# A change to a kernel

A Trainium2 kernel in raw Bass. Each change is traced through the code before it is run; then its result is given, and at the end why.

## The inputs

From the reference program:

~~~python
kernel_name = 'mk_gnn_resnorm_d2_gnn_r8_b397a4'
~~~

The reference program's inputs, by name, type and shape:

~~~text
x: float32 [2500, 256]
src: int32 [80000]
dst: int32 [80000]
edge_attr_64: float32 [80000, 64]
edge_type_8: int32 [80000]
L0_gnn_basis: float32 [4, 256, 256]
L0_gnn_comp: float32 [8, 4]
L0_gnn_loop_weight: float32 [256, 256]
L0_gnn_bias_param: float32 [256]
L1_gnn_W1: float32 [320, 256]
L1_gnn_b1: float32 [256]
L1_gnn_W2: float32 [256, 256]
L1_gnn_b2: float32 [256]
L1_gnn_Wg: float32 [320, 256]
L1_gnn_bg: float32 [256]
L1_gnn_gamma: float32 [256]
L1_gnn_beta: float32 [256]
~~~

## The kernel

This version passes the check below. Parts that the changes do not touch are left out, as marked.

~~~python
from contextlib import ExitStack
import concourse.bass as bass
from concourse import mybir
F32 = mybir.dt.float32
F32R = mybir.dt.float32r
I32 = mybir.dt.int32
ALU = mybir.AluOpType
ACT = mybir.ActivationFunctionType
# ... lines 9 to 14 stand in the diff
def build(nc, x, xT, src, dst, etype, edge_T, basis, comp, loop_w, bias0,
          W1, b1, W2, b2, Wg, bg, gamma, beta, out):
    N, D = x.shape
    G = src.shape[0]
    TILES = G * GROUP
    DE = edge_T.shape[0]
    NB, NR = basis.shape[0], comp.shape[0]
    C = D // P
    NT = N // NODE_TILE
    PAIRS = G // 2
    NWIN = 2 * -(-N // (2 * WIN))
    NPAD = NWIN * WIN
    KB = C * NB
    assert G % 2 == 1 and NT * NODE_TILE == N and NT % 2 == 0 and 2 * DE == P and KB == 8
    GE = GROUP * P
    h_table = nc.dram_tensor("node_table", [N, 2 * D], F32, kind="Internal").ap()
    x1_dram = nc.dram_tensor("x1_rows", [N, D], F32, kind="Internal").ap()
    ctx = ExitStack()
    with ctx:
        def sb(name, shape, dt=F32):
            return ctx.enter_context(nc.sbuf_tensor(name, shape, dt))
        def sem(name):
            return ctx.enter_context(nc.semaphore(name))
        bank = [ctx.enter_context(nc.psum_tensor(f"bank{i}", [P, 512], F32)) for i in range(8)]
        ident = sb("ident", [P, P])
        iota = sb("iota", [P, NPAD])
        ones_r = sb("ones_r", [64, P], F32R)
# ... lines 42 to 48 stand in the diff
        base_row = sb("base_row", [1, P], I32)
        span_f = sb("span_f", [1, 2])
        span_i = sb("span_i", [1, 2], I32)
        basis_sb = sb("basis_sb", [P, KB, D])
        loop_sb = sb("loop_sb", [P, C, D])
# ... lines 54 to 61 left out
        w2 = sb("w2", [P, C, D])
        w2_hi = sb("w2_hi", [P, C, D], F32R)
        w2_lo = sb("w2_lo", [P, C, D], F32R)
        b2_two = sb("b2_two", [64, D])
        b2_r = sb("b2_r", [64, D], F32R)
# ... lines 67 to 88 stand in the diff
            size = 1
            for n in shape:
                size *= n
            cuts.append(cuts[-1] + size)
            assert cuts[-1] <= 4 * GROUP * D
            return rows_flat[:, cuts[-2]:cuts[-1]]
        stage = cut(2, KB, NODE_TILE).rearrange("p (q k n) -> p q k n", q=2, k=KB)
        table_s = cut(2, 2 * D).rearrange("p (q n) -> p q n", q=2)
        y = cut(2, D).rearrange("p (q n) -> p q n", q=2)
        y2 = cut(2, D).rearrange("p (q n) -> p q n", q=2)
        x1_s = cut(2, D).rearrange("p (q n) -> p q n", q=2)
        x1T = cut(2, C, NODE_TILE).rearrange("p (q c n) -> p q c n", q=2, c=C)
        xT_s = sb("xT_s", [P, 2, C, NODE_TILE])
        x_s = sb("x_s", [P, 2, D])
        stats = sb("stats", [P, 2, 6])
        mv = sb("mv", [P, 2, 2])
        std = sb("std", [P, 2, 1])
        rstd = sb("rstd", [P, 2, 1])
        eps = sb("eps", [P, 1])
        ident_set, iota_set, consts = sem("ident_set"), sem("iota_set"), sem("consts")
        edges_in, weights_in, b2_in = sem("edges_in"), sem("weights_in"), sem("b2_in")
        pool_zeroed, floats_ready, iota_ready = sem("pool_zeroed"), sem("floats_ready"), sem("iota_ready")
        ext_ready, ext_turned, ext2_ready, span_ready, wide_ready, plan_wide, widest_ready, plan_ready = (
# ... lines 112 to 119 stand in the diff
        hot0_ready, whot_ready, sum0_ready, sum0_added, layer0_summed = (
            sem("hot0_ready"), sem("whot_ready"), sem("sum0_ready"), sem("sum0_added"), sem("layer0_summed"))
        node_in = [sem(f"node_in{q}") for q in range(2)]
        staged, mixed, mix_used, y_ready, stats_ready, var_ready, std_ready, rstd_ready = (
            sem("staged"), sem("mixed"), sem("mix_used"), sem("y_ready"), sem("stats_ready"), sem("var_ready"),
            sem("std_ready"), sem("rstd_ready"))
        x1_ready, x1_turned, x1T_ready = sem("x1_ready"), sem("x1_turned"), sem("x1T_ready")
        table_mm, table_ready = sem("table_mm"), sem("table_ready")
        x1_out, table_out = [sem(f"x1_out{q}") for q in range(2)], [sem(f"table_out{q}") for q in range(2)]
# ... lines 129 to 141 stand in the diff
            sem(f"f_{s}") for s in ("sum", "stats", "var", "std", "rstd", "norm", "scaled", "shifted", "res"))
        out_ready, passed = sem("out_ready"), sem("passed")
# ... lines 144 to 156 stand in the diff
            with eng.Fori(1, NT // 2 - 1) as i:
                step(0, 2 * i, i)
                step(1, 2 * i + 1, i)
# ... lines 160 to 176 stand in the diff
                return None
            return 2 * i + (k - lag) // GROUP, ((k - lag) // GROUP) % 2
        def settle(eng):
            eng.sem_inc(passed, 1)
        def nodes(n):
            return bass.ds(n * NODE_TILE, NODE_TILE)
# ... lines 183 to 197 stand in the diff
            def node_tile(q, n, i):
                sp.wait_ge(x1_ready, n + 1)
                sp.dma_start(x1_dram[nodes(n), :], x1_s[0:NODE_TILE, q, :]).then_inc(x1_out[q], 16)
                if not (static(n) and n >= NT - 2):
                    sp.wait_ge(mixed, n + 1)
                    sp.wait_ge(mix_used, n + 1)
                    load_nodes(q, n + 2)
                sp.wait_ge(table_ready, n + 1)
                sp.dma_start(h_table[nodes(n), :], table_s[0:NODE_TILE, q, :]).then_inc(table_out[q], 16)
            load_nodes(0, 0)
            load_nodes(1, 1)
# ... lines 209 to 224 stand in the diff
                sp.dma_start(x_s[0:NODE_TILE, q, :], x1_dram[nodes(n), :]).then_inc(x1_in[q], 16)
            def out_tile(q, n, i):
                sp.wait_ge(out_ready, n + 1)
                sp.dma_start(out[nodes(n), :], x1_s[0:NODE_TILE, q, :]).then_inc(out_done[q], 16)
                if not (static(n) and n >= NT - 2):
                    load_x1(q, n + 2)
            sp.wait_ge(mix_used, NT)
            load_x1(0, 0)
            load_x1(1, 1)
            node_pairs(sp, out_tile)
            for q in range(2):
                sp.wait_ge(out_done[q], 16 * (NT // 2))
# ... lines 237 to 270 stand in the diff
                return v.rearrange("(o n) -> o n", o=1).to_broadcast([P, n])
            for to, at in [
                (basis_sb[:, 0:NB, :], basis[:, 0:P, :].rearrange("b p n -> p b n")),
                (basis_sb[:, NB:KB, :], basis[:, P:D, :].rearrange("b p n -> p b n")),
# ... lines 275 to 298 left out
            def node_tile(q, n, i):
                act.wait_ge(var_ready, n + 1)
                act.activation(std[0:NODE_TILE, q, :], mv[0:NODE_TILE, q, 1:2], ACT.Sqrt,
                               bias=eps[0:NODE_TILE, 0:1]).then_inc(std_ready, 1)
# ... lines 303 to 308 left out
                act.activation(x1T[:, q, :, :].rearrange("p c n -> p (c n)"), bank[2 + q][:, 0:C * NODE_TILE],
                               ACT.Copy).then_inc(x1T_ready, 1)
# ... lines 311 to 313 left out
            def split_hi(g, q, i):
                act.wait_ge(edge_in[q], 32 * (i + 1))
                if not (static(g) and g < 2):
# ... lines 317 to 336 stand in the diff
            def out_tile(q, n, i):
                for h in range(2):
                    act.wait_ge(f_var, 2 * n + 1 + h)
                    act.activation(std[0:NODE_TILE, q, :], mv[0:NODE_TILE, q, 1:2], ACT.Sqrt,
                                   bias=eps[0:NODE_TILE, 0:1]).then_inc(f_std, 1)
# ... lines 342 to 348 left out
        def _(pe):
            pe.wait_ge(ident_set, 1)
            pe.wait_ge(ext_ready, 2)
            for s in range(2):
                pe.transpose(bank[s][0:G, 0:P], ext[:, s, 0:G], ident[:, :]).then_inc(ext_turned, 1)
            pe.wait_ge(wide_ready, 2)
            for s in range(2):
# ... lines 356 to 379 stand in the diff
                    if first:
                        for w in range(2):
                            step(q, w, w, True)
                    with pe.Fori(1 if first else 0, windows // 2 - 1) as w:
                        for v in range(2):
# ... lines 385 to 391 stand in the diff
                layer0(NWIN)
            pe.wait_ge(weights_in, 16 * 15)
            def mix(q, n, i):
# ... lines 395 to 401 left out
                for c in range(C):
                    last = pe.matmul(bank[q][0:NODE_TILE, 0:D], xT_s[:, q, c, :], loop_sb[:, c, :],
                                     start=False, stop=(c == C - 1))
                last.then_inc(mixed, 1)
            def node_tile(q, n, i):
# ... lines 407 to 411 left out
                for c in range(C):
                    last = pe.transpose(bank[2 + q][:, c * NODE_TILE:(c + 1) * NODE_TILE],
                                        x1_s[0:NODE_TILE, q, c * P:(c + 1) * P], ident[0:NODE_TILE, 0:NODE_TILE])
                last.then_inc(x1_turned, 1)
# ... lines 416 to 418 left out
                for c in range(C):
                    last = pe.matmul(bank[4 + q][0:NODE_TILE, :], x1T[:, q, c, :], wx[:, c, :],
                                     start=(c == 0), stop=(c == C - 1))
                last.then_inc(table_mm, 1)
            mix(0, 0, 0)
# ... lines 424 to 448 stand in the diff
                        for c in range(C):
# ... lines 450 to 457 stand in the diff
                        to = bank[4 + two][:, 0:D]
# ... lines 459 to 484 stand in the diff
            with pe.Else():
                layer1(NWIN)
            def out_tile(q, n, i):
                pe.wait_ge(sum_staged, n + 1)
                if not (static(n) and n < 2):
                    pe.wait_ge(f_sum, n - 1)
                for c in range(C):
                    last = pe.transpose(bank[2 + q][0:NODE_TILE, c * P:(c + 1) * P], stage[:, q, c, :], ident[:, :])
                last.then_inc(sum_turned, 1)
            node_pairs(pe, out_tile)
        @block.vector
        def _(dve):
            dve.memset(zero[:, :], 0.0).then_inc(consts, 1)
            dve.memset(b2_two[:, :], 0.0).then_inc(consts, 1)
# ... lines 499 to 506 stand in the diff
            dve.tensor_reduce(ext[:, 0, 0:G], by_group, AX.X, ALU.min).then_inc(ext_ready, 1)
            dve.tensor_reduce(ext[:, 1, 0:G], by_group, AX.X, ALU.max).then_inc(ext_ready, 1)
            dve.wait_ge(ext_turned, 2)
            dve.tensor_reduce(ext2[0:G, 0:1], bank[0][0:G, 0:P], AX.X, ALU.min).then_inc(ext2_ready, 1)
            dve.tensor_reduce(ext2[0:G, 1:2], bank[1][0:G, 0:P], AX.X, ALU.max).then_inc(ext2_ready, 1)
            dve.wait_ge(ext2_ready, 2)
            dve.tensor_tensor(ext2[0:G, 2:3], ext2[0:G, 1:2], ext2[0:G, 0:1], ALU.subtract).then_inc(span_ready, 1)
            dve.wait_ge(span_ready, 1)
            dve.tensor_copy(ext_wide[0:G, 0, :], ext2[0:G, 0:1].to_broadcast([G, P])).then_inc(wide_ready, 1)
            dve.tensor_copy(ext_wide[0:G, 1, :], ext2[0:G, 2:3].to_broadcast([G, P])).then_inc(wide_ready, 1)
            dve.wait_ge(plan_wide, 2)
            dve.tensor_copy(base_row[0:1, 0:G], bank[2][0:1, 0:G]).then_inc(plan_ready, 1)
            dve.tensor_reduce(span_f[0:1, 0:1], bank[3][0:1, 0:G], AX.X, ALU.max).then_inc(widest_ready, 1)
# ... lines 520 to 526 stand in the diff
            widest = dve.value_load(span_i[0:1, 0:1], min_val=0, max_val=N)
            dve.wait_ge(sums_zero, KB + C)
# ... lines 529 to 538 stand in the diff
            def layer0(windows):
                def comp_of_edges(q, g):
                    dve.tensor_tensor(
                        type_hot[:, :, :],
                        typ_f[:, bass.ds(g * GROUP, GROUP)].rearrange("p (j o) -> p j o", o=1).to_broadcast([P, GROUP, NR]),
                        iota[:, 0:NR].rearrange("p (o r) -> p o r", o=1).to_broadcast([P, GROUP, NR]),
                        ALU.is_equal).then_inc(type_hot_ready, 1)
                    dve.wait_ge(type_hot_ready, g + 1)
                    shape = [P, GROUP, NB, NR]
                    dve.tensor_tensor(
                        comp_prod[:, :, :, :],
                        type_hot[:, :, :].rearrange("p j (o r) -> p j o r", o=1).to_broadcast(shape),
                        comp_T[:, :, :].rearrange("p (o b) r -> p o b r", o=1).to_broadcast(shape),
                        ALU.mult).then_inc(comp_prod_ready, 1)
                    dve.wait_ge(comp_prod_ready, g + 1)
# ... lines 554 to 560 stand in the diff
                    shape = [P, GROUP, NB, WIN]
                    dve.tensor_tensor(
                        whot[:, slot, :, :, :],
                        hot[:, slot, :, :].rearrange("p j (o w) -> p j o w", o=1).to_broadcast(shape),
                        comp_e[:, q, :, :].rearrange("p j (b o) -> p j b o", o=1).to_broadcast(shape),
                        ALU.mult).then_inc(whot_ready, 1)
                def add(slot, s, base):
                    dve.wait_ge(sum0_ready, s + 1)
                    if not (static(s) and s == 0):
                        dve.wait_ge(sum0_added, s)
                    to = sumT0[:, :, bass.ds(base, WIN)]
                    dve.tensor_tensor(to, to, bank[6 + slot][:, 0:KB * WIN].rearrange("p (k w) -> p k w", k=KB),
                                      ALU.add).then_inc(sum0_added, 1)
                def release_rows():
# ... lines 575 to 604 stand in the diff
                layer0(1)
            with dve.Else():
                layer0(NWIN)
# ... lines 608 to 610 left out
            dve.tensor_copy(w2_hi[:, :, :], w2[:, :, :]).then_inc(w_hi, 1)
            dve.tensor_copy(b2_r[:, :], b2_two[:, :]).then_inc(w_hi, 1)
            dve.wait_ge(w_hi, 3)
            dve.tensor_tensor(we_lo[:, :], we[:, :], we_hi[:, :].bitcast(F32), ALU.subtract).then_inc(split_w, 2)
            dve.tensor_tensor(w2_lo[:, :, :], w2[:, :, :], w2_hi[:, :, :].bitcast(F32), ALU.subtract).then_inc(split_w, 2)
            dve.tensor_tensor(b2_r[32:33, :], b2_two[32:33, :], b2_r[32:33, :].bitcast(F32),
                              ALU.subtract).then_inc(split_w, 2)
# ... lines 618 to 637 left out
            def node_tile(q, n, i):
# ... lines 639 to 647 left out
                dve.tensor_tensor(table_s[0:T, q, :], bank[4 + q][0:T, :], bx_bc[0:T, :], ALU.add).then_inc(table_ready, 1)
            mixed_rows(0, 0, 0)
            node_pairs(dve, node_tile)
            def split_lo(g, q):
                dve.wait_ge(edge_hi, g + 1)
                dve.tensor_tensor(edge_r[DE:P, q, :], edge_f[DE:P, q, :], edge_r[DE:P, q, :].bitcast(F32),
                                  ALU.subtract).then_inc(edge_split, 1)
            def layer1(windows):
                split_lo(0, 0)
# ... lines 657 to 712 stand in the diff
            with dve.If(widest < WIN):
                layer1(1)
            with dve.Else():
                layer1(NWIN)
            def out_tile(q, n, i):
                dve.wait_ge(sum_turned, n + 1)
                dve.wait_ge(x1_in[q], 16 * (i + 1))
                dve.tensor_tensor(y[0:T, q, :], bank[2 + q][0:T, 0:D], x_s[0:T, q, :], ALU.add).then_inc(f_sum, 1)
# ... lines 721 to 739 left out
def kernel(x, src, dst, edge_attr_64, edge_type_8, L0_gnn_basis, L0_gnn_comp, L0_gnn_loop_weight,
# ... lines 741 to 746 left out
    N, D = x.shape
# ... lines 748 to 755 left out
        "dst": laid(np.asarray(dst).reshape(tiles, P).T),
        "etype": laid(np.asarray(edge_type_8).reshape(tiles, P).T),
# ... lines 758 to 770 left out
~~~

## The check

Each version is built for the chip and then run in the instruction-level simulator with its race detector on. The run must end, and the outputs must be finite and agree with the reference within bounds. A version can fail by a data race, a semaphore race, a deadlock, NaN or inf, wrong values, a read of memory that it has not written, or a refusal by the build. The simulator fills memory that was never written with NaN and refuses most reads of bytes that still belong to an earlier tile.

## Change 1, to the kernel above

~~~diff
--- before.py
+++ after.py
@@ -9,6 +9,7 @@
 AX = mybir.AxisListType
 P = 128
 GROUP = 5
+RING0 = 4
 WIN = 32
 NODE_TILE = 125
 EPS = 1e-5
@@ -42,7 +43,7 @@
         zero = sb("zero", [P, 1])
         dst_f = sb("dst_f", [P, TILES])
         typ_f = sb("typ_f", [P, TILES])
-        src_slot = sb("src_slot", [P, 2, GROUP], I32)
+        src_slot = sb("src_slot", [P, RING0, GROUP], I32)
         ext = sb("ext", [P, 2, P])
         ext2 = sb("ext2", [P, 4])
         ext_wide = sb("ext_wide", [P, 2, P])
@@ -67,22 +68,29 @@
         gamma_bc = sb("gamma_bc", [P, D])
         beta_bc = sb("beta_bc", [P, D])
         rows = sb("rows", [P, 2 * GROUP, 2 * D])
-        sumT0 = sb("sumT0", [P, KB, NPAD])
         sumT1 = sb("sumT1", [P, C, NPAD])
-        type_hot = sb("type_hot", [P, GROUP, NR])
-        comp_prod = sb("comp_prod", [P, GROUP, NB, NR])
-        comp_e = sb("comp_e", [P, 2, GROUP, NB])
         hot = sb("hot", [P, 2, GROUP, WIN])
-        whot = sb("whot", [P, 2, GROUP, NB, WIN])
+        hot_r = sb("hot_r", [P, 2, GROUP, WIN], F32R)
+        ctx0 = ExitStack()
+        with ctx0:
+            def sb0(name, shape, dt=F32):
+                return ctx0.enter_context(nc.sbuf_tensor(name, shape, dt))
+            sumT0 = sb0("sumT0", [P, KB, NPAD])
+            iota_i = sb0("iota_i", [P, NPAD], I32)
+            dst_i = sb0("dst_i", [P, TILES], I32)
+            typ_i = sb0("typ_i", [P, TILES], I32)
+            type_hot = sb0("type_hot", [P, GROUP, NR])
+            comp_prod = sb0("comp_prod", [P, GROUP, NB, NR])
+            comp_e = sb0("comp_e", [P, 2, GROUP, NB])
+            whot = sb0("whot", [P, 2, GROUP, NB, WIN])
         edge_f = sb("edge_f", [P, 2, GE])
         edge_r = sb("edge_r", [P, 2, GE], F32R)
-        h_hi = sb("h_hi", [P, 2, D], F32R)
-        h_lo = sb("h_lo", [P, 2, D], F32R)
-        msg = sb("msg", [P, 2 * GROUP, D])
-        iota_i = msg[:, :, :].rearrange("p t n -> p (t n)").bitcast(I32)
-        edge_words = edge_f[:, :, :].rearrange("p q n -> p (q n)").bitcast(I32)
-        dst_i, typ_i = edge_words[:, 0:TILES], edge_words[:, TILES:2 * TILES]
-        assert NPAD == 2 * GROUP * D and 2 * TILES <= 2 * GE
+        h_hi = sb("h_hi", [P, GROUP, D], F32R)
+        h_lo = sb("h_lo", [P, GROUP, D], F32R)
+        msg = sb("msg", [P, GROUP, D])
+        msg_hi = sb("msg_hi", [P, 2 * GROUP, D], F32R)
+        msg_lo = sb("msg_lo", [P, 2 * GROUP, D], F32R)
+        sum_rows = sb("sum_rows", [WIN, D])
         rows_flat = rows[:, :, :].rearrange("p t n -> p (t n)")
         cuts = [0]
         def cut(*shape):
@@ -112,8 +120,8 @@
             sem("ext_ready"), sem("ext_turned"), sem("ext2_ready"), sem("span_ready"), sem("wide_ready"),
             sem("plan_wide"), sem("widest_ready"), sem("plan_ready"))
         sums_zero, comp_turned, split_w, w_hi = sem("sums_zero"), sem("comp_turned"), sem("split_w"), sem("w_hi")
-        src0_in = [sem(f"src0_in{q}") for q in range(2)]
-        x_in = [sem(f"x_in{q}") for q in range(2)]
+        src0_in = [sem(f"src0_in{q}") for q in range(RING0)]
+        x_in = [sem(f"x_in{q}") for q in range(RING0)]
         x_used = sem("x_used")
         type_hot_ready, comp_prod_ready, comp_e_ready = (
             sem("type_hot_ready"), sem("comp_prod_ready"), sem("comp_e_ready"))
@@ -129,13 +137,15 @@
         src1_in = [sem(f"src1_in{q}") for q in range(2)]
         edge_in = [sem(f"edge_in{q}") for q in range(2)]
         edge_hi, edge_split = sem("edge_hi"), sem("edge_split")
-        row_in = [sem(f"row_in{q}") for q in range(2)]
+        row_in = [sem(f"row_in{q}") for q in range(2 * GROUP)]
         z_ready, pre_ready, gate_ready, turned = (
             sem("z_ready"), sem("pre_ready"), sem("gate_ready"), sem("turned"))
         hi_ready, lo_ready, core_ready, msg_ready = (
             sem("hi_ready"), sem("lo_ready"), sem("core_ready"), sem("msg_ready"))
-        hot1_ready, sum1_ready, sum1_added, layer1_summed = (
-            sem("hot1_ready"), sem("sum1_ready"), sem("sum1_added"), sem("layer1_summed"))
+        msg_hi_ready, msg_lo_ready = sem("msg_hi_ready"), sem("msg_lo_ready")
+        hot1_ready, sum1_ready, sum1_kept, sum1_turned, sum1_added, layer1_summed = (
+            sem("hot1_ready"), sem("sum1_ready"), sem("sum1_kept"), sem("sum1_turned"), sem("sum1_added"),
+            sem("layer1_summed"))
         x1_in = [sem(f"x1_in{q}") for q in range(2)]
         sum_staged, sum_turned = sem("sum_staged"), sem("sum_turned")
         f_sum, f_stats, f_var, f_std, f_rstd, f_norm, f_scaled, f_shifted, f_res = (
@@ -144,13 +154,14 @@
         out_done = [sem(f"out_done{q}") for q in range(2)]
         def static(v):
             return isinstance(v, int)
-        def pairs(eng, step):
-            step(0, 0, 0)
-            step(1, 1, 0)
-            with eng.Fori(1, PAIRS) as i:
-                step(0, 2 * i, i)
-                step(1, 2 * i + 1, i)
-            step(0, G - 1, PAIRS)
+        def rounds(eng, ring, step):
+            for q in range(ring):
+                step(q, q, 0)
+            with eng.Fori(1, G // ring) as i:
+                for q in range(ring):
+                    step(q, ring * i + q, i)
+            for q in range(G % ring):
+                step(q, G - G % ring + q, G // ring)
         def node_pairs(eng, step):
             step(0, 0, 0)
             step(1, 1, 0)
@@ -160,17 +171,18 @@
             step(0, NT - 2, NT // 2 - 1)
             step(1, NT - 1, NT // 2 - 1)
         def ticks(eng, tick):
-            for k in range(2 * GROUP):
-                tick(k, 0)
-            with eng.Fori(1, PAIRS) as i:
+            for i in range(2):
                 for k in range(2 * GROUP):
                     tick(k, i)
-            for k in range(2 * GROUP):
+            with eng.Fori(2, PAIRS) as i:
+                for k in range(2 * GROUP):
+                    tick(k, i)
+            for k in range(3 * GROUP):
                 tick(k, PAIRS)
         def tile_at(k, i, lag):
             if static(i) and not 0 <= 2 * GROUP * i + k - lag < TILES:
                 return None
-            return 2 * GROUP * i + (k - lag), (k - lag) % (2 * GROUP), (k - lag) % 2
+            return 2 * GROUP * i + (k - lag), (k - lag) % (2 * GROUP), (k - lag) % GROUP, (k - lag) % 2
         def group_at(k, i, lag):
             at = tile_at(k, i, lag)
             if at is None or (k - lag) % GROUP:
@@ -183,15 +195,15 @@
         block = ctx.enter_context(nc.Block())
         @block.sync
         def _(sp):
-            sp.dma_start(dst_i, dst).then_inc(edges_in, 16)
-            sp.dma_start(typ_i, etype).then_inc(edges_in, 16)
+            sp.dma_start(dst_i[:, :], dst).then_inc(edges_in, 16)
+            sp.dma_start(typ_i[:, :], etype).then_inc(edges_in, 16)
             sp.dma_start(comp_bc[:, :],
                          comp.rearrange("(o r) b -> o (r b)", o=1).to_broadcast([P, NR * NB])).then_inc(edges_in, 16)
             def load_src0(q, g, i):
-                if not (static(g) and g < 2):
+                if not (static(g) and g < RING0):
                     sp.wait_ge(x_in[q], 16 * GROUP * i)
                 sp.dma_start(src_slot[:, q, :], src[g, :, :]).then_inc(src0_in[q], 16)
-            pairs(sp, load_src0)
+            rounds(sp, RING0, load_src0)
             def load_nodes(q, n):
                 sp.dma_start(xT_s[:, q, :, :], xT[:, :, nodes(n)]).then_inc(node_in[q], 16)
                 sp.dma_start(x_s[0:NODE_TILE, q, :], x[nodes(n), :]).then_inc(node_in[q], 16)
@@ -209,16 +221,15 @@
             node_pairs(sp, node_tile)
             def load_edges(q, g, i):
                 if not (static(g) and g < 2):
-                    sp.wait_ge(row_in[q], 16 * GROUP * i)
+                    for j in range(GROUP):
+                        sp.wait_ge(row_in[q * GROUP + j], 16 * i)
                 sp.dma_start(src_slot[:, q, :], src[g, :, :]).then_inc(src1_in[q], 16)
                 if not (static(g) and g < 2):
                     sp.wait_ge(edge_split, g - 1)
                 for half in range(2):
                     sp.dma_start(edge_f[half * DE:(half + 1) * DE, q, :],
                                  edge_T[:, bass.ds(g * GE, GE)]).then_inc(edge_in[q], 16)
-            sp.wait_ge(x_in[0], 16 * GROUP * (PAIRS + 1))
-            sp.wait_ge(x_in[1], 16 * GROUP * PAIRS)
-            pairs(sp, load_edges)
+            rounds(sp, 2, load_edges)
             for q in range(2):
                 sp.wait_ge(x1_out[q], 16 * (NT // 2))
             def load_x1(q, n):
@@ -237,34 +248,47 @@
         @block.gpsimd
         def _(pool):
             pool.memset(ident[:, :], 0.0).then_inc(pool_zeroed, 1)
-            pool.iota(iota_i, [[1, NPAD]], base=0, channel_multiplier=0).then_inc(iota_set, 1)
+            pool.iota(iota_i[:, :], [[1, NPAD]], base=0, channel_multiplier=0).then_inc(iota_set, 1)
             pool.wait_ge(pool_zeroed, 1)
             pool.affine_select(out=ident[:, :], in_=ident[:, :], compare_op=ALU.not_equal, fill=1.0,
                                base=0, pattern=[[-1, P]], channel_multiplier=1).then_inc(ident_set, 1)
+            x_slots = rows[:, :, :].rearrange("p t (h n) -> p (t h) n", h=2)
             def gather_x(q, g, i):
                 pool.wait_ge(src0_in[q], 16 * (i + 1))
-                if not (static(g) and g < 2):
-                    pool.wait_ge(x_used, g - 1)
-                settle(pool)
+                if not (static(g) and g < RING0):
+                    pool.wait_ge(x_used, g - (RING0 - 1))
+                    settle(pool)
                 for j in range(GROUP):
                     pool.indirect_dma_start(
-                        out=rows[:, q * GROUP + j, 0:D], out_offset=None, in_=x,
+                        out=x_slots[:, q * GROUP + j, :], out_offset=None, in_=x,
                         in_offset=bass.IndirectOffsetOnAxis(ap=src_slot[:, q, j:j + 1], axis=0)).then_inc(x_in[q], 16)
-            pairs(pool, gather_x)
-            def gather_rows(q, g, i):
-                pool.wait_ge(src1_in[q], 16 * (i + 1))
-                if not (static(g) and g < 2):
-                    pool.wait_ge(msg_ready, GROUP * (g - 1))
-                settle(pool)
-                for j in range(GROUP):
-                    pool.indirect_dma_start(
-                        out=rows[:, q * GROUP + j, :], out_offset=None, in_=h_table,
-                        in_offset=bass.IndirectOffsetOnAxis(ap=src_slot[:, q, j:j + 1], axis=0)).then_inc(row_in[q], 16)
+            rounds(pool, RING0, gather_x)
             for q in range(2):
                 pool.wait_ge(table_out[q], 16 * (NT // 2))
                 pool.wait_ge(x1_out[q], 16 * (NT // 2))
-            pool.wait_ge(x_used, G)
-            pairs(pool, gather_rows)
+            def gather_row(k, i, lag):
+                t, ten, five, _ = tile_at(k, i, lag)
+                if at := group_at(k, i, lag):
+                    pool.wait_ge(src1_in[at[1]], 16 * (i + (k - lag) // (2 * GROUP) + 1))
+                    settle(pool)
+                if not (static(t) and t < 2 * GROUP):
+                    pool.wait_ge(msg_ready, t - (2 * GROUP - 1))
+                    settle(pool)
+                pool.indirect_dma_start(
+                    out=rows[:, ten, :], out_offset=None, in_=h_table,
+                    in_offset=bass.IndirectOffsetOnAxis(ap=src_slot[:, ten // GROUP, five:five + 1], axis=0)
+                ).then_inc(row_in[ten], 16)
+            def tick(k, i):
+                if tile_at(k, i, -GROUP):
+                    gather_row(k, i, -GROUP)
+                if at := tile_at(k, i, 6):
+                    t, ten, five, _ = at
+                    pool.wait_ge(msg_hi_ready, t + 1)
+                    pool.tensor_tensor(msg_lo[:, ten, :], msg[:, five, :], msg_hi[:, ten, :].bitcast(F32),
+                                       ALU.subtract).then_inc(msg_lo_ready, 1)
+            for t in range(GROUP):
+                gather_row(t, 0, 0)
+            ticks(pool, tick)
         @block.scalar
         def _(act):
             def row(v, n):
@@ -317,20 +341,47 @@
                     act.wait_ge(z_ready, GROUP * (g - 1))
                 act.activation(edge_r[:, q, :], edge_f[:, q, :], ACT.Copy).then_inc(edge_hi, 1)
             split_hi(0, 0, 0)
-            def tick(k, i):
-                if at := group_at(k, i, -3):
-                    split_hi(*at, i + (k + 3) // (2 * GROUP))
-                if at := tile_at(k, i, 0):
-                    t, ten, two = at
-                    act.wait_ge(pre_ready, t + 1)
-                    act.activation(rows[:, ten, D:2 * D], rows[:, ten, D:2 * D], ACT.Sigmoid).then_inc(gate_ready, 1)
-                if at := tile_at(k, i, 1):
-                    t, ten, two = at
-                    act.wait_ge(turned, t + 1)
-                    if not (static(t) and t < 2):
-                        act.wait_ge(core_ready, t - 1)
-                    act.activation(h_hi[:, two, :], bank[2 + two][:, 0:D], ACT.Relu).then_inc(hi_ready, 1)
-            ticks(act, tick)
+            widest = act.value_load(span_i[0:1, 0:1], min_val=0, max_val=N)
+            def layer1(windows):
+                def keep(s):
+                    act.wait_ge(sum1_ready, s + 1)
+                    if not (static(s) and s == 0):
+                        act.wait_ge(sum1_turned, s)
+                    act.activation(sum_rows[:, :], bank[6][0:WIN, 0:D], ACT.Copy).then_inc(sum1_kept, 1)
+                def tick(k, i):
+                    if at := group_at(k, i, -3):
+                        split_hi(*at, i + (k + 3) // (2 * GROUP))
+                    if at := tile_at(k, i, 1):
+                        t, ten, _, _ = at
+                        act.wait_ge(pre_ready, t + 1)
+                        act.activation(rows[:, ten, D:2 * D], rows[:, ten, D:2 * D], ACT.Sigmoid).then_inc(gate_ready, 1)
+                    if at := tile_at(k, i, 5):
+                        t, ten, five, _ = at
+                        if (at := group_at(k, i, 5)) and not (static(at[0]) and at[0] < 2):
+                            act.wait_ge(sum1_ready, (at[0] - 1) * windows)
+                        act.wait_ge(msg_ready, t + 1)
+                        act.activation(msg_hi[:, ten, :], msg[:, five, :], ACT.Copy).then_inc(msg_hi_ready, 1)
+                    if at := tile_at(k, i, 1):
+                        t, _, five, two = at
+                        act.wait_ge(turned, t + 1)
+                        if not (static(t) and t < GROUP):
+                            act.wait_ge(core_ready, t - (GROUP - 1))
+                        act.activation(h_hi[:, five, :], bank[2 + two][:, 0:D], ACT.Relu).then_inc(hi_ready, 1)
+                    if windows == 1:
+                        if at := group_at(k, i, 12):
+                            keep(at[0])
+                    elif at := group_at(k, i, 11):
+                        g, q = at
+                        settle(act)
+                        if static(g) and g == 0:
+                            keep(0)
+                        with act.Fori(1 if static(g) and g == 0 else 0, windows) as w:
+                            keep(g * windows + w)
+                ticks(act, tick)
+            with act.If(widest < WIN):
+                layer1(1)
+            with act.Else():
+                layer1(NWIN)
             act.wait_ge(layer1_summed, 1)
             def stage_sum1(q, n):
                 act.activation(stage[:, q, 0:C, :], sumT1[:, :, nodes(n)], ACT.Copy).then_inc(sum_staged, 1)
@@ -356,24 +407,23 @@
                 pe.matmul(bank[2 + s][:, 0:G], ext_wide[0:G, s, :], ident[0:G, 0:G]).then_inc(plan_wide, 1)
             pe.wait_ge(plan_ready, 2)
             widest = pe.value_load(span_i[0:1, 0:1], min_val=0, max_val=N)
-            def group_sums(rhs, lhs, to, width):
-                for c in range(C):
-                    for j in range(GROUP):
-                        last = pe.matmul(to[:, c * width:(c + 1) * width], lhs(j, c), rhs(j),
-                                         start=(j == 0), stop=(j == GROUP - 1))
-                return last
+            x_slots = rows[:, :, :].rearrange("p t (h n) -> p (t h) n", h=2)
             def layer0(windows):
                 def step(q, slot, s, first):
                     pe.wait_ge(whot_ready, s + 1)
                     if not first:
                         pe.wait_ge(sum0_added, s - 1)
-                    return group_sums(lambda j: whot[:, slot, j, :, :].rearrange("p b w -> p (b w)"),
-                                      lambda j, c: rows[:, q * GROUP + j, c * P:(c + 1) * P],
-                                      bank[6 + slot], NB * WIN).then_inc(sum0_ready, 1)
+                    for c in range(C):
+                        for j in range(GROUP):
+                            last = pe.matmul(bank[6 + slot][:, c * NB * WIN:(c + 1) * NB * WIN],
+                                             x_slots[:, q * GROUP + j, c * P:(c + 1) * P],
+                                             whot[:, slot, j, :, :].rearrange("p b w -> p (b w)"),
+                                             start=(j == 0), stop=(j == GROUP - 1))
+                    last.then_inc(sum0_ready, 1)
                 def group(q, g, i):
                     pe.wait_ge(x_in[q], 16 * GROUP * (i + 1))
                     if windows == 1:
-                        step(q, q, g, static(g) and g < 2)
+                        step(q, q % 2, g, static(g) and g < 2)
                         return
                     first = static(g) and g == 0
                     settle(pe)
@@ -385,7 +435,7 @@
                             step(q, v, g * windows + 2 * w + v, False)
                     step(q, 0, g * windows + windows - 2, False)
                     step(q, 1, g * windows + windows - 1, False)
-                pairs(pe, group)
+                rounds(pe, RING0, group)
             with pe.If(widest < WIN):
                 layer0(1)
             with pe.Else():
@@ -424,25 +474,37 @@
             node_pairs(pe, node_tile)
             pe.wait_ge(split_w, 6)
             def layer1(windows):
-                def step(q, slot, s, first):
+                def sums(q, slot, s):
                     pe.wait_ge(hot1_ready, s + 1)
-                    if not first:
-                        pe.wait_ge(sum1_added, s - 1)
-                    return group_sums(lambda j: hot[:, slot, j, :],
-                                      lambda j, c: msg[:, q * GROUP + j, c * P:(c + 1) * P],
-                                      bank[6 + slot], WIN).then_inc(sum1_ready, 1)
+                    if not (static(s) and s == 0):
+                        pe.wait_ge(sum1_kept, s)
+                    for j in range(GROUP):
+                        for part in (msg_hi, msg_lo):
+                            last = pe.matmul(bank[6][0:WIN, 0:D], hot_r[:, slot, j, :], part[:, q * GROUP + j, :],
+                                             start=(j == 0 and part is msg_hi),
+                                             stop=(j == GROUP - 1 and part is msg_lo))
+                    last.then_inc(sum1_ready, 1)
+                def turn(s):
+                    pe.wait_ge(sum1_kept, s + 1)
+                    if not (static(s) and s == 0):
+                        pe.wait_ge(sum1_added, s)
+                    settle(pe)
+                    for c in range(C):
+                        last = pe.transpose(bank[7][:, c * WIN:(c + 1) * WIN], sum_rows[:, c * P:(c + 1) * P],
+                                            ident[0:WIN, 0:WIN])
+                    last.then_inc(sum1_turned, 1)
                 def tick(k, i):
                     if at := tile_at(k, i, 0):
-                        t, ten, two = at
+                        t, ten, five, two = at
                         if at := group_at(k, i, 0):
                             pe.wait_ge(edge_split, at[0] + 1)
                         if not (static(t) and t < 2):
                             pe.wait_ge(pre_ready, t - 1)
-                        lhs = edge_r[:, ten // GROUP, (ten % GROUP) * P:(ten % GROUP + 1) * P]
+                        lhs = edge_r[:, ten // GROUP, five * P:(five + 1) * P]
                         pe.matmul(bank[two][:, :], lhs, we_hi[:, :], start=True, stop=False)
                         pe.matmul(bank[two][:, :], lhs, we_lo[:, :], start=False, stop=True).then_inc(z_ready, 1)
                     if at := tile_at(k, i, 1):
-                        t, ten, two = at
+                        t, ten, _, two = at
                         pe.wait_ge(pre_ready, t + 1)
                         if not (static(t) and t < 2):
                             pe.wait_ge(lo_ready, t - 1)
@@ -450,8 +512,8 @@
                             last = pe.transpose(bank[2 + two][:, c * P:(c + 1) * P],
                                                 rows[:, ten, c * P:(c + 1) * P], ident[:, :])
                         last.then_inc(turned, 1)
-                    if at := tile_at(k, i, 2):
-                        t, ten, two = at
+                    if at := tile_at(k, i, 3):
+                        t, _, five, two = at
                         pe.wait_ge(lo_ready, t + 1)
                         if not (static(t) and t < 2):
                             pe.wait_ge(msg_ready, t - 1)
@@ -459,26 +521,29 @@
                         pe.matmul(to, ones_r[:, :], b2_r[:, :], start=True, stop=False)
                         for c in range(C):
                             part = slice(c * P, (c + 1) * P)
-                            pe.matmul(to, h_hi[:, two, part], w2_hi[:, c, :], start=False, stop=False)
-                            pe.matmul(to, h_hi[:, two, part], w2_lo[:, c, :], start=False, stop=False)
-                            last = pe.matmul(to, h_lo[:, two, part], w2_hi[:, c, :], start=False, stop=(c == C - 1))
+                            pe.matmul(to, h_hi[:, five, part], w2_hi[:, c, :], start=False, stop=False)
+                            pe.matmul(to, h_hi[:, five, part], w2_lo[:, c, :], start=False, stop=False)
+                            last = pe.matmul(to, h_lo[:, five, part], w2_hi[:, c, :], start=False, stop=(c == C - 1))
                         last.then_inc(core_ready, 1)
-                    if at := group_at(k, i, 8):
+                    if at := group_at(k, i, 11):
                         g, q = at
-                        pe.wait_ge(msg_ready, GROUP * (g + 1))
+                        pe.wait_ge(msg_lo_ready, GROUP * (g + 1))
                         if windows == 1:
-                            step(q, q, g, static(g) and g < 2)
+                            sums(q, q, g)
                         else:
+                            settle(pe)
                             first = static(g) and g == 0
-                            settle(pe)
                             if first:
-                                for w in range(2):
-                                    step(q, w, w, True)
-                            with pe.Fori(1 if first else 0, windows // 2 - 1) as w:
+                                sums(q, 0, 0)
+                                turn(0)
+                                sums(q, 1, 1)
+                                turn(1)
+                            with pe.Fori(1 if first else 0, windows // 2) as w:
                                 for v in range(2):
-                                    step(q, v, g * windows + 2 * w + v, False)
-                            step(q, 0, g * windows + windows - 2, False)
-                            step(q, 1, g * windows + windows - 1, False)
+                                    sums(q, v, g * windows + 2 * w + v)
+                                    turn(g * windows + 2 * w + v)
+                    if windows == 1 and (at := group_at(k, i, 13)):
+                        turn(at[0])
                 ticks(pe, tick)
             with pe.If(widest < WIN):
                 layer1(1)
@@ -499,8 +564,8 @@
             dve.memset(ones_r[:, :].bitcast(F32), 1.0).then_inc(consts, 1)
             dve.memset(eps[:, :], EPS).then_inc(consts, 1)
             dve.wait_ge(edges_in, 48)
-            dve.tensor_copy(dst_f[:, :], dst_i).then_inc(floats_ready, 1)
-            dve.tensor_copy(typ_f[:, :], typ_i).then_inc(floats_ready, 1)
+            dve.tensor_copy(dst_f[:, :], dst_i[:, :]).then_inc(floats_ready, 1)
+            dve.tensor_copy(typ_f[:, :], typ_i[:, :]).then_inc(floats_ready, 1)
             dve.tensor_copy(comp_T[:, :, :], comp_bc[:, :].rearrange("p (r b) -> p b r", r=NR)).then_inc(comp_turned, 1)
             dve.wait_ge(floats_ready, 2)
             by_group = dst_f[:, :].rearrange("p (g j) -> p g j", j=GROUP)
@@ -520,7 +585,7 @@
             dve.wait_ge(widest_ready, 1)
             dve.tensor_copy(span_i[0:1, 0:1], span_f[0:1, 0:1]).then_inc(plan_ready, 1)
             dve.wait_ge(iota_set, 1)
-            dve.tensor_copy(iota[:, :], iota_i).then_inc(iota_ready, 1)
+            dve.tensor_copy(iota[:, :], iota_i[:, :]).then_inc(iota_ready, 1)
             dve.wait_ge(iota_ready, 1)
             dve.wait_ge(comp_turned, 1)
             dve.wait_ge(plan_ready, 2)
@@ -529,10 +594,10 @@
             def base_of(g):
                 at = base_row[0:1, g:g + 1] if static(g) else base_row[0:1, bass.ds(g, 1)]
                 return dve.value_load(at, min_val=0, max_val=NPAD - WIN)
-            def make_hot(slot, g, base, ready):
+            def make_hot(to, g, base, ready):
                 shape = [P, GROUP, WIN]
                 return dve.tensor_tensor(
-                    hot[:, slot, :, :],
+                    to,
                     dst_f[:, bass.ds(g * GROUP, GROUP)].rearrange("p (j o) -> p j o", o=1).to_broadcast(shape),
                     iota[:, bass.ds(base, WIN)].rearrange("p (o w) -> p o w", o=1).to_broadcast(shape),
                     ALU.is_equal).then_inc(ready, 1)
@@ -554,7 +619,7 @@
                     dve.tensor_reduce(comp_e[:, q, :, :], comp_prod[:, :, :, :], AX.X, ALU.add).then_inc(comp_e_ready, 1)
                     dve.wait_ge(comp_e_ready, g + 1)
                 def weigh(q, slot, g, s, base, first):
-                    make_hot(slot, g, base, hot0_ready)
+                    make_hot(hot[:, slot, :, :], g, base, hot0_ready)
                     dve.wait_ge(hot0_ready, s + 1)
                     if not first:
                         dve.wait_ge(sum0_ready, s - 1)
@@ -575,30 +640,30 @@
                     dve.sem_inc(x_used, 1)
                 if windows == 1:
                     def group(q, g, i):
-                        comp_of_edges(q, g)
-                        weigh(q, q, g, g, base_of(g), static(g) and g < 2)
+                        comp_of_edges(q % 2, g)
+                        weigh(q % 2, q % 2, g, g, base_of(g), static(g) and g < 2)
                         if not (static(g) and g == 0):
-                            add(1 - q, g - 1, base_of(g - 1))
+                            add(1 - q % 2, g - 1, base_of(g - 1))
                             release_rows()
-                    pairs(dve, group)
-                    add(0, G - 1, base_of(G - 1))
+                    rounds(dve, RING0, group)
+                    add((G - 1) % 2, G - 1, base_of(G - 1))
                     release_rows()
                 else:
                     def group(q, g, i):
-                        comp_of_edges(q, g)
+                        comp_of_edges(q % 2, g)
                         settle(dve)
                         first = static(g) and g == 0
                         if first:
                             for w in range(2):
-                                weigh(q, w, g, w, w * WIN, True)
+                                weigh(0, w, g, w, w * WIN, True)
                                 add(w, w, w * WIN)
                         with dve.Fori(1 if first else 0, windows // 2) as w:
                             for v in range(2):
                                 s = g * windows + 2 * w + v
-                                weigh(q, v, g, s, (2 * w + v) * WIN, False)
+                                weigh(q % 2, v, g, s, (2 * w + v) * WIN, False)
                                 add(v, s, (2 * w + v) * WIN)
                         release_rows()
-                    pairs(dve, group)
+                    rounds(dve, RING0, group)
                 dve.wait_ge(sum0_added, G * windows)
                 dve.sem_inc(layer0_summed, 1)
             with dve.If(widest < WIN):
@@ -657,56 +722,55 @@
                 def hot1(slot, g, s, base, first):
                     if not first:
                         dve.wait_ge(sum1_ready, s - 1)
-                    make_hot(slot, g, base, hot1_ready)
-                def add(slot, s, base):
-                    dve.wait_ge(sum1_ready, s + 1)
+                    make_hot(hot_r[:, slot, :, :], g, base, hot1_ready)
+                def add(s, base):
+                    dve.wait_ge(sum1_turned, s + 1)
                     if not (static(s) and s == 0):
                         dve.wait_ge(sum1_added, s)
                     to = sumT1[:, :, bass.ds(base, WIN)]
-                    dve.tensor_tensor(to, to, bank[6 + slot][:, 0:C * WIN].rearrange("p (c w) -> p c w", c=C),
+                    dve.tensor_tensor(to, to, bank[7][:, 0:C * WIN].rearrange("p (c w) -> p c w", c=C),
                                       ALU.add).then_inc(sum1_added, 1)
                 def tick(k, i):
                     if at := group_at(k, i, -2):
                         split_lo(*at)
                     if at := tile_at(k, i, 0):
-                        t, ten, two = at
-                        if at := group_at(k, i, 0):
-                            dve.wait_ge(row_in[at[1]], 16 * GROUP * (i + 1))
+                        t, ten, _, two = at
+                        dve.wait_ge(row_in[ten], 16 * (i + 1))
                         dve.wait_ge(z_ready, t + 1)
                         dve.tensor_tensor(rows[:, ten, :], bank[two][:, :], rows[:, ten, :], ALU.add).then_inc(pre_ready, 1)
-                    if at := tile_at(k, i, 1):
-                        t, ten, two = at
+                    if at := tile_at(k, i, 2):
+                        t, _, five, two = at
                         dve.wait_ge(hi_ready, t + 1)
-                        dve.scalar_tensor_tensor(out=h_lo[:, two, :], in0=bank[2 + two][:, 0:D], scalar=0.0,
-                                                 in1=h_hi[:, two, :].bitcast(F32), op0=ALU.max,
+                        dve.scalar_tensor_tensor(out=h_lo[:, five, :], in0=bank[2 + two][:, 0:D], scalar=0.0,
+                                                 in1=h_hi[:, five, :].bitcast(F32), op0=ALU.max,
                                                  op1=ALU.subtract).then_inc(lo_ready, 1)
-                    if at := tile_at(k, i, 2):
-                        t, ten, two = at
-                        if (at := group_at(k, i, 2)) and not (static(at[0]) and at[0] < 2):
-                            dve.wait_ge(sum1_ready, (at[0] - 1) * windows)
+                    if at := tile_at(k, i, 4):
+                        t, ten, five, two = at
+                        if not (static(t) and t < GROUP):
+                            dve.wait_ge(msg_lo_ready, t - (GROUP - 1))
                         dve.wait_ge(gate_ready, t + 1)
                         dve.wait_ge(core_ready, t + 1)
-                        dve.tensor_tensor(msg[:, ten, :], rows[:, ten, D:2 * D], bank[4 + two][:, 0:D],
+                        dve.tensor_tensor(msg[:, five, :], rows[:, ten, D:2 * D], bank[4 + two][:, 0:D],
                                           ALU.mult).then_inc(msg_ready, 1)
                     if windows == 1:
-                        if at := group_at(k, i, 7):
+                        if at := group_at(k, i, 10):
                             g, q = at
                             hot1(q, g, g, base_of(g), static(g) and g < 2)
-                        if at := group_at(k, i, 9):
-                            g, q = at
-                            add(q, g, base_of(g))
-                    elif at := group_at(k, i, 8):
+                        if at := group_at(k, i, 14):
+                            add(at[0], base_of(at[0]))
+                    elif at := group_at(k, i, 11):
                         g, q = at
+                        settle(dve)
                         first = static(g) and g == 0
                         if first:
                             for w in range(2):
                                 hot1(w, g, w, w * WIN, True)
-                                add(w, w, w * WIN)
+                                add(w, w * WIN)
                         with dve.Fori(1 if first else 0, windows // 2) as w:
                             for v in range(2):
                                 s = g * windows + 2 * w + v
                                 hot1(v, g, s, (2 * w + v) * WIN, False)
-                                add(v, s, (2 * w + v) * WIN)
+                                add(s, (2 * w + v) * WIN)
                 ticks(dve, tick)
                 dve.wait_ge(sum1_added, G * windows)
                 dve.sem_inc(layer1_summed, 1)
~~~

### Trace

1. Hunks in order.
- `RING0 = 4`; `src_slot` grows from 2 to 4 slots.
- `hot_r` is new. `ctx0` opens an inner ExitStack holding `sumT0`, `iota_i`, `dst_i`, `typ_i`, `type_hot`, `comp_prod`, `comp_e`, `whot`. The old aliases on `msg` and `edge_f` go. `h_hi`, `h_lo` and `msg` become GROUP deep; `msg_hi`, `msg_lo`, `sum_rows` are new.
- `src0_in` and `x_in` become 4 semaphores, `row_in` 10; new are `msg_hi_ready`, `msg_lo_ready`, `sum1_kept`, `sum1_turned`.
- `rounds` replaces `pairs`; `ticks` has two static trips and a 15-tick tail; `tile_at` returns four values.
- SP: `load_src0` on a ring of 4; `load_edges` waits per row semaphore; the two `x_in` waits before it go.
- Pool: `gather_x` into 20 slots of `rows`; `gather_row` per tile; a subtract makes `msg_lo`.
- Scalar: a branch on `widest`, `msg_hi`, and `keep` from bank 6 to `sum_rows`.
- PE: layer-1 sums into bank 6 as [32, D], `turn` into bank 7.
- Vector: new lags, `hot_r`, `add` from bank 7.

2. Shapes. The removed `assert NPAD == 2 * GROUP * D` held in the passing kernel, so NPAD = 10·D. `KB == 8` = C·NB, and `bank[4 + q][0:NODE_TILE, :]` takes 2·D = 512 columns from `wx`, so D = 256 and C = 2, giving NPAD = 2560. `rows` is [P, 10, 512]; `x_slots` is 20 slots of 256, and the highest index, 3·5+4 = 19, fits.

3. `rounds` coverage: for ring 4, static groups 0..3, then 4i+q up to 4·(G//4)−1, then G%4 tail groups at trip G//4. Every group occurs once. `load_src0` at trip i waits `x_in[q]` ≥ 80·i, which is the full count of all earlier gathers on that slot. `gather_x` for g=4 waits `x_used` ≥ 1, so group 0 is released. With PE parity `q % 2` and G odd, the last group uses (G−1)%2 = 0, and the DVE tail adds from that slot. Closed.

4. Layer-1 order. Tile t: sum at tick t, `pre_ready`; sigmoid and relu at t+1; `h_lo` at t+2; core at t+3; `msg` at t+4; `msg_hi` at t+5; `msg_lo` at t+6. Does Pool block? `gather_row` at tick k handles tile k+5 and waits `msg_ready` ≥ k−4, meaning message k−5, made at tick k−1. It needs `msg_lo_ready` ≥ (k−5)−4, from tile k−10, computed by Pool at tick k−4. No cycle.

5. Group part, one window: `hot_r` at tick 5g+10, sums at 5g+11 after `msg_lo_ready` ≥ 5(g+1), met by Pool at tick 5g+10; `keep` at 5g+12, `turn` at 5g+13, `add` at 5g+14. For g = G−1 the last is tick k=14 of the tail, inside `range(3 * GROUP)`. `msg_hi` of group g reuses a slot of g−2 and waits `sum1_ready` ≥ g−1, supplied at tick 5g+1. Closed. The many-window branch alternates sums, keep, turn and add one at a time with waits on each side. Closed.

6. PSUM: bank 6 is written by `sums` after `sum1_kept` ≥ s and read by `keep` after `sum1_ready` ≥ s+1; bank 7 is written by `turn` after `sum1_added` ≥ s. Opening matmul has `start=True` only for j=0 in `msg_hi`, one group per bank. Pool's subtract touches SBUF only, as the Trainium skill's page "PSUM — Partial Sum Buffer" demands of GpSimd. Closed.

7. The allocation. `with ctx0:` ends after `whot = sb0(...)`, so eight tensors are released there, and `edge_f` and all later `sb` calls are made after. In raw Bass a tensor is deallocated on leaving its context, so later allocations take those bytes. Which ones, and is the old content dead by then?

8. Offsets from the start of the released region, bytes per partition. `sumT0` is 8·2560·4 = 81920, at 0. After the release: `edge_f` 5120, `edge_r` 5120, `h_hi` 5120, `h_lo` 5120, `msg` 5120, `msg_hi` 10240, `msg_lo` 10240, `sum_rows` 1024, which ends at 47104. The names from `stage` to `x1T` are cuts of `rows` and take nothing. Then `xT_s` = 2·2·125·4 = 2000, ending about 49104; `x_s` = 2·256·4 = 2048, ending about 51152; `stats`, `mv`, `std`, `rstd`, `eps` follow. Padding moves these slightly, but all lie below 81920, inside `sumT0`. Row k of `sumT0` is 10240 bytes, so `xT_s` and `x_s` fall in k=4, near columns 1536 to 2548.

9. Are `edge_f` and the messages safe? `load_edges` follows `node_pairs(sp, node_tile)`, whose last trip waits `table_ready` ≥ NT, after every mix; by then the sums are consumed. These overlaps close. `iota_i`, at 81920 and above, is not reached by anything later.

10. Are `xT_s` and `x_s` safe? SP's order is `rounds(sp, RING0, load_src0)`, then `load_nodes(0, 0)` and `load_nodes(1, 1)`. The body of `load_nodes` begins with `sp.dma_start(xT_s[:, q, :, :], ...)` and `sp.dma_start(x_s[...])`, with no wait. The last thing SP waited for is `x_in[q]` ≥ 80·i, i.e. that the gathers of groups up to about G−5 landed. Gathers landing do not say that PE or DVE used the rows.

11. Meanwhile DVE runs `add`: `to = sumT0[:, :, bass.ds(base, WIN)]`, `tensor_tensor(to, to, bank...)`, for all k. The final groups, at least G−4 to G−1, have nothing that orders their adds against these DMAs. With many windows each group sweeps all 2560 columns, k=4 included. With one window the bases follow `base_row`, whose values are data, but the later reads remain: the staging of `sumT0` into `stage` covers every node column over the node tiles, and SP's first `load_nodes` waits for none of it.

12. Could a later wait repair it? `load_nodes(q, n + 2)` waits `x1_ready` ≥ n+1, `mixed` ≥ n+1 and `mix_used` ≥ n+1, while tiles near n = 12 to 19 still need columns 1536 to 2500 of row 4. So even on a slow schedule the node data replaces sums not yet staged. `layer0_summed` exists, but SP's printed lines never wait on it. The old code gave `xT_s` its own bytes, since `sumT0` came from `sb`.

13. `eps` has a second fault: `dve.memset(eps[:, :], EPS)` happens at the start, while its bytes, near column 8 of row 5, belong to `sumT0`, which is zeroed and accumulated afterwards. The Sqrt bias would then be a zero or a sum. `stats` and `mv` also write into rows still to be staged.

14. Ranking. On every schedule the unordered `xT_s`/`x_s` DMA writes against `sumT0` adds and staging reads come during layer 0, before any output exists; a race detector reports that. The damaged `eps` and sums, as wrong values or NaN, would show only later. The build is not expected to object, because reuse after release is normal. The forecast is a data race.

Verdict before the run: it fails with a data race (chance of passing: 6 in 100).

### Result

The version read memory that it had not written, or went out of bounds.

~~~text
RuntimeError: Attempt to read data for sbuf tensor sumT0 (id: 40) accessed memory that's potentially conflicting with
  - x_s (line 36, 
~~~

## Trying a fix

Steps 8, 10 and 11 found this. The message names `sumT0` as the tensor read and `x_s` as a conflicting owner, and is cut after `line 36`. `xT_s`, `x_s` and the five statistics tensors, `eps` included, need bytes outside `ctx0`.

~~~diff
--- before.py
+++ after.py
@@ -72,4 +72,11 @@
         hot = sb("hot", [P, 2, GROUP, WIN])
         hot_r = sb("hot_r", [P, 2, GROUP, WIN], F32R)
+        xT_s = sb("xT_s", [P, 2, C, NODE_TILE])
+        x_s = sb("x_s", [P, 2, D])
+        stats = sb("stats", [P, 2, 6])
+        mv = sb("mv", [P, 2, 2])
+        std = sb("std", [P, 2, 1])
+        rstd = sb("rstd", [P, 2, 1])
+        eps = sb("eps", [P, 1])
         ctx0 = ExitStack()
         with ctx0:
@@ -107,11 +114,4 @@
         x1_s = cut(2, D).rearrange("p (q n) -> p q n", q=2)
         x1T = cut(2, C, NODE_TILE).rearrange("p (q c n) -> p q c n", q=2, c=C)
-        xT_s = sb("xT_s", [P, 2, C, NODE_TILE])
-        x_s = sb("x_s", [P, 2, D])
-        stats = sb("stats", [P, 2, 6])
-        mv = sb("mv", [P, 2, 2])
-        std = sb("std", [P, 2, 1])
-        rstd = sb("rstd", [P, 2, 1])
-        eps = sb("eps", [P, 1])
         ident_set, iota_set, consts = sem("ident_set"), sem("iota_set"), sem("consts")
         edges_in, weights_in, b2_in = sem("edges_in"), sem("weights_in"), sem("b2_in")
~~~

Allocated before `ctx0` opens, the seven tensors keep bytes of their own, so early node loads and the `eps` memset no longer meet `sumT0`. Only layer-1 tensors reuse the region, written after `table_ready` shows the sums consumed. About 4.2 KB joins the layer-0 peak, but `edge_f`, `edge_r`, `h_hi`, `h_lo` and `msg` have left it, so space should hold. The new layer-1 pipeline, not yet reached, remains the main risk. Chance of passing: 82 in 100.

The patched version passed the check.

The patched version passed, and it was not run on a chip. The pass bears out the forecast that the space holds; the layer-1 pipeline, which the forecast called the main risk, passed as far as the check's inputs reach it. Without padding the seven tensors take 4132 bytes, which is 4.1 KB and not the forecast's 4.2 KB. The patch cures the fault: none of the seven tensors shares bytes with `sumT0` any more, and no wait is added. It gives up only the reuse of released bytes by these seven tensors. The seven were moved together and the message is cut after `x_s`, so no run tells which others had to move.

## Why change 1 failed

A tensor released with `ctx0` may give its bytes to a later one if, on the shared bytes, the first write of the later tensor follows the last read or write of the older. The check's text names a refused read of bytes that still belong to an earlier tile; here the message refuses a read of the older `sumT0` that conflicts with the later `x_s`. Before the change `sumT0` and the seven tensors came from `sb` in one open context, so none of them shared bytes.

A chip could be harmed too (not run): no printed wait holds the two node loads back until the last adds, so the DMA can replace sums that are still to be read. The lines that stage `sumT0` into `stage` are left out, so the staging reads of steps 11 and 12 are inferred; the adds are printed.

The trace in hindsight. Steps 7 to 12 reached the cause; step 14 picked the wrong report: "a race detector reports that." It assumed that a missing order is always reported as a race. The check's text also names a refused read of bytes that still belong to an earlier tile, and two named tensors on the same bytes point to that kind of report. The words "On every schedule" in step 14 also go too far: a write that nothing orders may come after layer 0, when only the staging reads of step 12 are left to harm.

Step 13 goes too far in its last sentence. By the same offsets, `stats` falls in row 4 from column 2548, past the nodes: NPAD = 2560 and NODE_TILE = 125 give N = 2500. `mv`, `std` and `rstd` fall in columns 0 to 7 of row 5, which belong to the first node tile and are staged before its statistics exist. Barring padding, they write into rows 4 and 5 but strike no column there that is still to be staged. The `eps` fault holds as far as printed: its early `memset` is overlaid by later sums. No run shows it, the zeroing lines are left out, and the patched version does not have it, since `eps` moved too.

To carry over. When a change frees a scoped group of SBUF tensors, lay out each later allocation over the freed bytes and find the wait that puts its first write after the last read or write of the old tensor on those bytes. Where two named tensors share bytes and that wait is missing, expect this simulator's refusal of the read, not only a race report.
